# A change to a kernel

A Trainium2 kernel in raw Bass. Each change is traced through the code before it is run; then its result is given, and at the end why.

## The inputs

From the reference program:

~~~python
kernel_name = 'mk_seq_postln_d2_jaxref_r8_f2ff04'
~~~

The reference program's inputs, by name, type and shape:

~~~text
L0_attn_x: float32 [2, 1024, 128]
L0_attn_Wq: float32 [128, 128]
L0_attn_bq: float32 [128]
L0_attn_Wk: float32 [128, 128]
L0_attn_bk: float32 [128]
L0_attn_Wv: float32 [128, 1024]
L0_attn_bv: float32 [1024]
L0_attn_gamma: float32 [128]
L0_attn_beta: float32 [128]
L0_ffn_w1_w: float32 [512, 128]
L0_ffn_w1_s: float32 [512]
L0_ffn_w2_w: float32 [512, 128]
L0_ffn_w2_s: float32 [512]
L0_ffn_h1_w: float32 [512, 512]
L0_ffn_h1_s: float32 [512]
L0_ffn_h2_w: float32 [512, 512]
L0_ffn_h2_s: float32 [512]
L0_ffn_w3_w: float32 [128, 512]
L0_ffn_w3_s: float32 [128]
L1_attn_Wq: float32 [128, 128]
L1_attn_Wk: float32 [128, 128]
L1_attn_Wv: float32 [128, 128]
L1_attn_conv_q: float32 [128, 4]
L1_attn_conv_k: float32 [128, 4]
L1_attn_conv_v: float32 [128, 4]
L1_attn_Wb: float32 [128, 4]
L1_attn_fir_short: float32 [4, 32, 3]
L1_attn_fir_long: float32 [4, 32, 31]
L1_attn_Wg: float32 [128, 4]
L1_attn_bg: float32 [4]
L1_attn_Wl: float32 [128, 12]
L1_attn_bl: float32 [12]
L1_attn_log_temp: float32 [4]
L1_attn_rms_w: float32 [32]
L1_attn_Wo: float32 [128, 128]
L1_ffn_k0: bool [256, 512]
L1_ffn_k1: bool [512, 512]
L1_ffn_k2: bool [512, 128]
L1_ffn_s0: float32 []
L1_ffn_s1: float32 []
L1_ffn_s2: float32 []
~~~

## The kernel

This version passes the check below. Parts that the changes do not touch are left out, as marked.

~~~python
import concourse.bass as bass
from concourse import mybir
from contextlib import ExitStack
F32, F32R, BF16, U8 = mybir.dt.float32, mybir.dt.float32r, mybir.dt.bfloat16, mybir.dt.uint8
ALU = mybir.AluOpType
ACT = mybir.ActivationFunctionType
AX = mybir.AxisListType
P = 128
D = 128
B, S = 2, 1024
NT = B * S // P
GT = 512
GROUPS = B * S // GT
# ... lines 14 to 17 left out
FH = 512
FB = FH // P
LN_EPS = 1e-5
C = 32
CONV, FIRS, FIRL = 4, 3, 31
# ... lines 23 to 41 left out
def program(nc, dr, out_dram, x_dram, q_scratch, k_scratch, ctx):
    def sb(name, shape, dt=F32):
        return ctx.enter_context(nc.sbuf_tensor(name, shape, dt))
    def sem(name):
        return ctx.enter_context(nc.semaphore(name))
    ps = ctx.enter_context(nc.psum_tensor("ps", [P, 8, 512], F32))
    X = sb("X", [P, NT, D])
    ident, ident_bf = sb("ident", [P, P]), sb("ident_bf", [P, P], BF16)
# ... lines 50 to 66 left out
    def sbw(name, shape, dt=F32):
        return ffn_weights.enter_context(nc.sbuf_tensor(name, shape, dt))
# ... lines 69 to 77 left out
    def sb(name, shape, dt=F32):
        return sub.enter_context(nc.sbuf_tensor(name, shape, dt))
# ... lines 80 to 85 left out
    MAXB, RINGB, PVB = 0, 4, 7
# ... lines 87 to 89 left out
    xnT = sb("xnT", [P, 2, GT])
    qsp_first, ksp_first = sb("qsp", [P, 2, 2, GT], F32R), sb("ksp", [P, 2, 2, GT], F32R)
    qsp_last, ksp_last = (w[:, 0:4 * GT].rearrange("p (g a t) -> p g a t", g=2, a=2) for w in (w_hi, w_lo))
    qsp = [qsp_first[:, 0], qsp_first[:, 1], qsp_last[:, 0], qsp_last[:, 1]]
    ksp = [ksp_first[:, 0], ksp_first[:, 1], ksp_last[:, 0], ksp_last[:, 1]]
    qst, kst = sb("qst", [P, STACKS, S], F32R), sb("kst", [P, STACKS, S], F32R)
# ... lines 96 to 100 left out
    prob = sb("prob", [P, PROBS, S])
# ... lines 102 to 104 left out
    sub.close()
    sub = ExitStack()
    def sb3(name, shape, dt=F32):
        return sub.enter_context(nc.sbuf_tensor(name, shape, dt))
    x1t_hi, x1t_lo = sb3("xt_hi", [P, GT], F32R), sb3("xt_lo", [P, GT], F32R)
    hf = sb3("hf", [P, FB, GT])
    h2_hi, h2_lo = sb3("h_hi", [P, 3, FB, GT], F32R), sb3("h_lo", [P, 3, FB, GT], F32R)
    y2_feat = sb3("y_feat", [P, GT])
    mv2, st62, rs2 = sb3("mv2", [P, GROUPS, 4, 2]), sb3("st62", [P, GROUPS, 4, 6]), sb3("rs2", [P, GROUPS, 4])
    sub.close()
    ffn_weights.close()
    sub = ExitStack()
    def sb4(name, shape, dt=F32):
        return sub.enter_context(nc.sbuf_tensor(name, shape, dt))
    def sb_kept(name, shape, dt=F32):
        return ctx.enter_context(nc.sbuf_tensor(name, shape, dt))
    k0, k1, k2 = sb_kept("k0", [P, 2, FH], U8), sb_kept("k1", [P, FB, FH], U8), sb_kept("k2", [P, FB, D], U8)
    sw0 = sb_kept("sw0", [P, FH], F32R)
    s_in, s_out, s_sign = sb_kept("s_in", [P, 3]), sb_kept("s_out", [P, 3]), sb_kept("s_sign", [P, 2])
    s_twice = sb_kept("s_twice", [P, 1])
    XCOLS = S + CONV - 1
    TAPS = FIRL + FIRS
    STEPS = 31
    vtok = sb4("vtok", [P, NT, P])
    sq = sb4("sq", [P, 2, GT])
    gates, mixw = sb4("gates", [P, NT, 8]), sb4("mixw", [P, NT, 12])
    gmax, gsum = sb4("gmax", [P, NT, 4]), sb4("gsum", [P, NT, 4])
    keep_local = sb4("keep_local", [P, NT, 4])
# ... lines 133 to 142 stand in the diff
    filtered = sb4("filtered", [P, 2, 4, GT])
    ka = sb4("ka", [P, NT, 4, 2, C])
    vk = sb4("vk", [P, NT, 4, 2, C])
    low = sb4("low", [P, 4, NT, C])
    xf = sb4("xf", [P, GT])
    x_hi, x_lo = sb4("x_hi4", [P, B, XCOLS], F32R), sb4("x_lo4", [P, B, XCOLS], F32R)
    vpad = sb4("vpad", [P, B, S + FIRL - 1])
    kq = sb4("kq", [P, 2, B * S])
# ... lines 151 to 153 left out
    filtered_tok = filtered[:].rearrange("p k h (n g e) -> p k g n h e", n=4, g=4)
    blend = low[:].rearrange("p h (a n) e -> p (h a) (n e)", a=1)
    osq, oT = (vk[:, 8 * i:8 * i + 4].rearrange("p n h a e -> p (n h a e)").rearrange("p (i t) -> p i t", i=2) for i in range(2))
    mv3, st63, rs3 = mv, st6, rs
    low_dram = nc.dram_tensor("low_dram", (B, 4, 8, 4, C, C), F32, kind="Internal").ap()
    inv_dram = nc.dram_tensor("inv_dram", (B, 4, 8, 4, C, C), F32, kind="Internal").ap()
    def uw(b, r, n, h):
        o = (4 * n + h) * 64
        return inv_flat[r, b].rearrange("p i e -> p (i e)")[:, o:o + 64]
    def rows(ap, g):
        return ap[:, GT * g:GT * g + GT]
    def v_rows(g):
        return vpad[:, g // 2, FIRL - 1 + GT * (g % 2):FIRL - 1 + GT * (g % 2) + GT]
    def heads(ap):
        return ap.rearrange("p (n h e) -> p n h e", h=4, e=C)
    def per_head(ap):
# ... lines 170 to 175 stand in the diff
    sb5("live", [P, LIVE])
    h_hi, h_lo = sb5("h_hi5", [P, 2, FB, GT], F32R), sb5("h_lo5", [P, 2, FB, GT], F32R)
    y_feat = sb5("y_feat5", [P, GT])
    mv4, st64, rs4 = sb5("mv4", [P, GROUPS, 4, 2]), sb5("st64", [P, GROUPS, 4, 6]), sb5("rs4", [P, GROUPS, 4])
    x_hi_flat, x_lo_flat = x_hi[:].rearrange("p b c -> p (b c)"), x_lo[:].rearrange("p b c -> p (b c)")
# ... lines 181 to 186 stand in the diff
        def sem_first(name):
            first_sems.append(sem(name))
            return first_sems[-1]
        x_in = [sem_first(f"x_in{g}") for g in range(GROUPS)]
        ln_weights_in, qk_weights_in, wv_in = sem_first("ln_weights_in"), sem_first("qk_weights_in"), sem_first("wv_in")
        qk_bias_in = sem_first("qk_bias_in")
# ... lines 193 to 204 left out
        pv_done, folded_ready, out_divided, out_added = sem_first("pv_done"), sem_first("folded_ready"), sem_first("out_divided"), sem_first("out_added")
        dve_step, pool_step = sem("dve_step"), sem("pool_step")
# ... lines 207 to 240 left out
        def sem4(name, n=1):
            made = [next(again, None) or sem(f"{name}{i}") for i in range(n)]
            return made if n > 1 else made[0]
        rest_in, signs_in = sem4("rest_in"), sem4("signs_in")
        diag_ready, wo_scaled = sem4("diag_ready"), sem4("wo_scaled")
        xT_psum, xf_ready, xhi_ready, xlo_ready = sem4("x2T_psum"), sem4("xf_ready"), sem4("xhi_ready"), sem4("xlo_ready")
        conv_psum, silu_done = sem4("conv_psum"), sem4("silu_done4")
        gates_psum, gates_biased, gates_exp, beta_ready, mix_done = (sem4("gates_psum"), sem4("gates_biased"), sem4("gates_exp"),
                                                                     sem4("beta_ready"), sem4("mix_done"))
        sq_ready, ss_psum, ln_done, rn_ready, normed = (sem4("sq_ready"), sem4("ss_psum"), sem4("ln_done"), sem4("rn_ready"),
                                                        sem4("qk_normed"))
        vtok_psum, vtok_ready, ktok_psum, ktok_ready, vb_ready, kb_ready = (
            sem4("vtok_psum"), sem4("vtok_ready"), sem4("ktok_psum"), sem4("ktok_ready"), sem4("vb_ready", 2), sem4("kb_ready", 2))
        tri_psum, att_psum, tri_masked, att_ready, low_ready = (sem4("tri_psum"), sem4("att_psum"), sem4("tri_masked"),
# ... lines 255 to 260 stand in the diff
            sem4("uw_psum"), sem4("uw_ready"), sem4("mg_psum"), sem4("m_ready"), sem4("g_ready"), sem4("b_psum"), sem4("b_ready"))
        state_psum, state_ready, o_begun, o_psum = sem4("state_psum"), sem4("state_ready"), sem4("o_begun"), sem4("o_psum")
        local_ready = sem4("local_ready")
        blended, osq_ready, oss_ready, ors_ready, o_scaled = (sem4("blended"), sem4("osq_ready"), sem4("oss_ready"), sem4("ors_ready"),
                                                              sem4("o_scaled"))
        oT_psum, oT_ready, y_psum, stats_ready, rstd_ready, x3_ready = (
            sem4("oT_psum"), sem4("oT_ready"), sem4("y4_psum"), sem4("ln3_stats"), sem4("ln3_rstd"), sem4("x3_ready"))
        o_piece, gated, y4_added = sem4("o_piece"), sem4("o_gated"), sem4("y4_added")
        signs_ready = sem4("signs_ready")
        x3T_psum, x3T_hi, x3T_lo = sem4("x3T_psum"), sem4("x3T_hi"), sem4("x3T_lo")
        hid_psum, hi_ready, lo_ready = sem4("hid5_psum", 2), sem4("h5_hi_ready"), sem4("h5_lo_ready")
        y5_psum, y5_scaled, y5T_psum, y5_added = sem4("y5_psum"), sem4("y5_scaled"), sem4("y5T_psum"), sem4("y5_added")
        stats5_ready, rstd5_ready, out_ready, stored = sem4("ln4_stats"), sem4("ln4_rstd"), sem4("out_ready"), sem4("stored")
        @block.sync
        def _(sp):
# ... lines 276 to 278 left out
            def store_q(g, rows, done):
                b, cols = g // 2, slice(GT * (g % 2), GT * (g % 2) + GT)
                sp.wait_ge(q_lo, g + 1)
                sp.dma_start(q_scratch[b, rows, 0:2, cols], qsp[g][rows].bitcast(F32)).then_inc(done, 16)
                sp.dma_start(q_scratch[b, rows, 2:3, cols], qsp[g][rows, 0:1].bitcast(F32)).then_inc(done, 16)
            def store_k(g, rows, done):
                b, cols = g // 2, slice(GT * (g % 2), GT * (g % 2) + GT)
                sp.wait_ge(k_lo, g + 1)
                sp.dma_start(k_scratch[b, rows, 1:3, cols], ksp[g][rows].bitcast(F32)).then_inc(done, 16)
                sp.dma_start(k_scratch[b, rows, 0:1, cols], ksp[g][rows, 0:1].bitcast(F32)).then_inc(done, 16)
# ... lines 289 to 291 left out
            def load_stacks(h):
                b, p = h // 8, h % STACKS
                rows = slice(DK0 * (h % 8), DK0 * (h % 8) + DK0)
# ... lines 295 to 311 left out
            for r in (48, 112):
                sp.dma_start(kst[r:r + 2, :, :].bitcast(F32), ones_row.rearrange("p (o t) -> p o t", o=1).broadcast_to([2, STACKS, S])).then_inc(ones_in, 16)
# ... lines 314 to 331 left out
            for h in range(NH):
# ... lines 333 to 347 left out
                if h == 7:
                    for i, n in enumerate(CONVS):
                        sp.dma_start(wqkv[:, i, :], dr[f"L1_attn_W{n}"]).then_inc(w4_in, 16)
                        sp.dma_start(tap_rows[:, i, :], dr[f"L1_attn_conv_{n}"].rearrange("(o c) k -> o (c k)", o=1).broadcast_to([P, P * CONV])).then_inc(w4_in, 16)
# ... lines 352 to 355 left out
                if h == 8:
# ... lines 357 to 359 left out
                    for dst, name, n in ((gate_bias[:, 0:4], "bg", 4), (gate_bias[:, 4:16], "bl", 12), (temp[:], "log_temp", 4)):
                        sp.dma_start(dst, dr["L1_attn_" + name].rearrange("(o n) -> o n", o=1).broadcast_to([P, n])).then_inc(w4_in, 16)
# ... lines 362 to 369 left out
            for h in range(4):
                sp.dma_start(rmsw[32 * h:32 * h + 32, :], dr["L1_attn_rms_w"].rearrange("(p o) -> p o", o=1)).then_inc(rest_in, 16)
            sp.dma_start(k0[:], dr["L1_ffn_k0"].rearrange("(a p) n -> p a n", p=P)).then_inc(signs_in, 16)
            sp.dma_start(k1[:], dr["L1_ffn_k1"].rearrange("(a p) n -> p a n", p=P)).then_inc(signs_in, 16)
            sp.dma_start(k2[:], dr["L1_ffn_k2"].rearrange("(a p) n -> p a n", p=P)).then_inc(signs_in, 16)
            for i in range(3):
                sp.dma_start(s_in[:, i:i + 1], dr[f"L1_ffn_s{i}"].rearrange("(o n) -> o n", o=1).broadcast_to([P, 1])).then_inc(signs_in, 16)
            for b in range(B):
                sp.wait_ge(low_ready[b], 2)
                for h in range(4):
# ... lines 380 to 390 stand in the diff
                sp.dma_start(out_tiles[:, 4 * g:4 * g + 4, :], X[:, 4 * g:4 * g + 4, :]).then_inc(stored, 16)
            sp.wait_ge(stored, 16 * GROUPS)
        def invert(engine, eng, link, b):
            eng.wait_ge(low_in[b], 16)
            for j in range(C - 1):
                n, m = j + 1, C - 1 - j
                part = prod[:, b, 0:n, 0:m]
                link(engine.tensor_tensor(part, lp[:, b, j + 1:C, j:j + 1].rearrange("p i o -> p o i").broadcast_to([P, n, m]),
                                          tp[:, b, 0:n, j:j + 1].broadcast_to([P, n, m]), ALU.mult))
                ins = engine.tensor_tensor(tp[:, b, 0:n, j + 1:C], tp[:, b, 0:n, j + 1:C], part, ALU.subtract)
# ... lines 401 to 407 left out
        def times_beta(engine, eng, g):
            for i, ready, done in ((0, vtok_ready, vb_ready), (1, ktok_ready, kb_ready)):
                eng.wait_ge(ready, g + 1)
                for n in range(4):
                    t = 4 * g + n
                    src = vtok[:, t, :].rearrange("p (h e) -> p h e", h=4) if i == 0 else ka[:, t, :, 0, :]
                    last = engine.tensor_tensor(vk[:, t, :, i, :], src,
                                                gates[:, t, 0:4].rearrange("p (h o) -> p h o", o=1).broadcast_to([P, 4, C]), ALU.mult)
                last.then_inc(done[g // 2], 1)
        def triangles_times_beta(engine, eng, g):
            eng.wait_ge(tri_masked, g + 1)
            t = 4 * g
            for h in range(4):
                tri = low[:, h, t:t + 4, :]
                last = engine.tensor_tensor(tri, tri, gates[:, t:t + 4, h:h + 1].broadcast_to([P, 4, C]), ALU.mult)
            last.then_inc(low_ready[g // 2], 1)
        @block.scalar
        def _(act):
            def split_x1(g):
                act.wait_ge(x1T_psum, g + 1)
                nc.scalar.copy(x1t_hi[:], ps[:, 1, :]).then_inc(x1T_hi, 1)
            def silus(g):
                for o in range(FB):
# ... lines 431 to 434 left out
            def gated_hi(g):
                for o in range(FB):
                    act.wait_ge(h_ready, 4 * g + o + 1)
                    nc.scalar.copy(h2_hi[:, 0, o, :], hf[:, o, :]).then_inc(hi2_ready, 1)
            def gelu(g, layer, o):
                act.wait_ge(hid2_psum, 8 * g + 4 * (layer - 1) + o + 1)
                act.wait_ge(lo2_ready, 12 * g + 4 * (layer - 1) + o + 1)
                bank, scale = ps[:, 4 * (layer - 1) + o, :], ffn_scale[:, 1 + layer, o:o + 1]
                nc.scalar.activation(hf[:, o, :], bank, ACT.Gelu, scale=scale)
                nc.scalar.activation(h2_hi[:, layer, o, :], bank, ACT.Gelu, scale=scale).then_inc(hi2_ready, 1)
# ... lines 445 to 449 left out
            def load_x(g):
# ... lines 451 to 453 left out
                nc.scalar.copy(xf[:], ps[:, 0, :]).then_inc(xf_ready, 1)
                cols = slice(CONV - 1 + GT * (g % 2), CONV - 1 + GT * (g % 2) + GT)
                nc.scalar.copy(x_hi[:, g // 2, cols], ps[:, 0, :]).then_inc(xhi_ready, 1)
# ... lines 457 to 463 left out
            def vtok_copy(g):
                act.wait_ge(vtok_psum, g + 1)
                nc.scalar.copy(vtok[:, 4 * g:4 * g + 4, :].rearrange("p n d -> p (n d)"), ps[:, 0, :]).then_inc(vtok_ready, 1)
            def ktok_copy(g):
                act.wait_ge(ktok_psum, g + 1)
                nc.scalar.copy(ka[:, 4 * g:4 * g + 4, :, 0, :], heads(ps[:, 0, :])).then_inc(ktok_ready, 1)
            for dst, src in ((gam, "gamma"), (bet, "beta")):
                act.dma_start(dst[:], dr["L0_attn_" + src].rearrange("(p o) -> p o", o=1)).then_inc(ln_weights_in, 16)
            for dst, src in ((wq, "Wq"), (wk, "Wk")):
                act.dma_start(dst[:], dr["L0_attn_" + src]).then_inc(qk_weights_in, 16)
            for dst, src in ((bq, "bq"), (bk, "bk")):
                act.dma_start(dst[:], dr["L0_attn_" + src].rearrange("(p o) -> p o", o=1)).then_inc(qk_bias_in, 16)
# ... lines 476 to 499 left out
            nc.scalar.copy(bv_all[:], ps[:, BV_BANK, 0:P]).then_inc(bv_spread, 1)
# ... lines 501 to 508 left out
            for i, unit in enumerate(ring_order):
                act.wait_ge(ring_psum, i + 1)
                if unit[0] == "shift":
# ... lines 512 to 514 left out
                    nc.scalar.copy(shift_sb[:, u % 2, :], ps[0:8, RINGB + i % RING, 0:P]).then_inc(ring_done, 1)
                else:
# ... lines 517 to 520 left out
                    nc.scalar.activation(prob[:, n % PROBS, GT * (t % 2):GT * (t % 2) + GT], ps[:, RINGB + i % RING, :], ACT.Exp,
# ... lines 522 to 530 left out
            for g in range(GROUPS):
                for layer in (1, 2):
                    for o in range(FB):
# ... lines 534 to 543 left out
            for g in range(GROUPS):
                for i in range(3):
                    act.wait_ge(conv_psum, 3 * g + i + 1)
# ... lines 547 to 555 left out
                    ktok_copy(g - 1)
                act.wait_ge(gates_biased, g + 1)
                nc.scalar.preload_act_table_set("natural_log_exp_and_others")
                nc.scalar.activation(gates[:, 4 * g:4 * g + 4, :], gates[:, 4 * g:4 * g + 4, :], ACT.Exp, scale=-1.0)
                nc.scalar.activation(mixw[:, 4 * g:4 * g + 4, :], mixw[:, 4 * g:4 * g + 4, :], ACT.Exp).then_inc(gates_exp, 1)
                norms(g, 0)
# ... lines 562 to 584 stand in the diff
                    act.wait_ge(oss_ready, i - 1)
                nc.scalar.activation(osq[:, i % 2, :], blend[:, FINAL[i], :], ACT.Square).then_inc(osq_ready, 1)
            def norms_of_o(i):
                g = FINAL[i]
                act.wait_ge(oss_ready, i + 1)
                nc.scalar.activation(ors[:, g, :], oss[:, g, :], ACT.Ln, scale=1.0 / C, bias=eps_rms[:, 0:1]).then_inc(ln_done, 1)
                act.wait_ge(ln_done, 2 * GROUPS + i + 1)
                nc.scalar.activation(ors[:, g, :], ors[:, g, :], ACT.Exp, scale=-0.5).then_inc(ors_ready, 1)
            def load_oT(i):
# ... lines 594 to 596 left out
                nc.scalar.copy(oT[:, i % 2, :], ps[:, OT_BANK, :]).then_inc(oT_ready, 1)
            def transposed(i):
                act.wait_ge(x3T_psum, i + 1)
                nc.scalar.activation(xt_hi, ps[:, X3T_BANK[i], :], ACT.Copy, scale=s_sign[:, 0:1]).then_inc(x3T_hi, 1)
            def relus(i, layer, blocks):
                for o in blocks:
# ... lines 603 to 616 left out
            relus(0, 0, range(FB))
# ... lines 618 to 627 left out
            relus(1, 0, range(FB))
# ... lines 629 to 640 left out
        def _(pool):
# ... lines 642 to 659 left out
            def sum_heads(src, dst, done):
# ... lines 661 to 663 left out
                nc.gpsimd.tensor_tensor(dst[:].rearrange("p (n o) -> p n o", o=1), n8[:, :, 0:1], n8[:, :, 1:2], ALU.add).then_inc(done, 1)
# ... lines 665 to 672 left out
            def split_shift(u):
# ... lines 674 to 677 left out
                nc.gpsimd.tensor_tensor(nsplit[:, u % 2, 4:8], nmx[:, u % 2, :], nsplit[:, u % 2, 0:4].bitcast(F32),
                                        ALU.subtract).then_inc(shift_split, 1)
            def finish_head(h):
# ... lines 681 to 684 left out
                nc.gpsimd.tensor_tensor(tile, tile, att[:].rearrange("p m e -> p (m e)"), ALU.add).then_inc(out_added, 1)
            def split_weights(i):
                cols = slice(512 * i, 512 * i + 512)
                nc.gpsimd.tensor_copy(w_hi[:, cols], w_raw[:, cols]).then_inc(w_split, 1)
                pool.wait_ge(w_split, 2 * i + 1)
                nc.gpsimd.tensor_tensor(w_lo[:, cols], w_raw[:, cols], w_hi[:, cols].bitcast(F32), ALU.subtract).then_inc(w_split, 1)
            def convolve_weights(i):
# ... lines 692 to 694 left out
                taps = tap_rows[:, i, :].rearrange("p (c k) -> p k c", k=CONV)
# ... lines 696 to 698 left out
            def split_convolved(i):
# ... lines 700 to 702 left out
                nc.gpsimd.tensor_tensor(wc_lo[:, i], wc_full, wc_hi[:, i].bitcast(F32), ALU.subtract).then_inc(wc_ready, 1)
# ... lines 704 to 707 left out
            def make_masks(h):
                q = slice(32 * h, 32 * h + 32)
                link(nc.gpsimd.memset(head_ones[q, q], 1.0))
                link(nc.gpsimd.tensor_copy(eye32[q, :], ident[q, q]))
# ... lines 712 to 747 left out
            pool.wait_ge(cleared, 1)
            link(nc.gpsimd.memset(xf[:, 0:2 * (CONV - 1)], 0.0))
            for b in range(B):
                link(nc.gpsimd.tensor_copy(x_hi[:, b, 0:CONV - 1], xf[:, 0:CONV - 1]))
                link(nc.gpsimd.tensor_copy(x_lo[:, b, 0:CONV - 1], xf[:, 0:CONV - 1]))
            nc.gpsimd.memset(vpad[:, :, 0:FIRL - 1], 0.0).then_inc(padded, 1)
# ... lines 754 to 760 stand in the diff
            nc.gpsimd.tensor_tensor(fir_diag[:, 0:FIRL, :], eye.broadcast_to([P, FIRL, C]),
                                    fir_l[:].rearrange("p (t o) -> p t o", o=1).broadcast_to([P, FIRL, C]), ALU.mult)
            nc.gpsimd.tensor_tensor(fir_diag[:, FIRL:TAPS, :], eye.broadcast_to([P, FIRS, C]),
                                    fir_s[:].rearrange("p (t o) -> p t o", o=1).broadcast_to([P, FIRS, C]), ALU.mult).then_inc(diag_ready, 1)
            nc.gpsimd.tensor_scalar(wo1[:], wo1[:], rmsw[:, 0:1], None, ALU.mult).then_inc(wo_scaled, 1)
            for g in range(2):
# ... lines 767 to 769 left out
            invert(nc.gpsimd, pool, link, 0)
            pool.wait_ge(signs_in, 16 * 6)
            link(nc.gpsimd.tensor_scalar(s_sign[:, 0:2], s_in[:, 0:2], 0.0, 2.0, ALU.is_ge, ALU.mult))
            link(nc.gpsimd.tensor_scalar(s_sign[:, 0:2], s_sign[:, 0:2], -1.0, None, ALU.add))
            link(nc.gpsimd.tensor_tensor(s_out[:, 0:2], s_in[:, 0:2], s_sign[:, 0:2], ALU.mult))
            link(nc.gpsimd.tensor_scalar(s_out[:, 2:3], s_in[:, 2:3], 8.0, None, ALU.mult))
# ... lines 776 to 786 stand in the diff
                                               vtok[:, 4 * g:4 * g + 4, :].rearrange("p n (h e) -> p n h e", h=4),
# ... lines 788 to 793 stand in the diff
                nc.gpsimd.tensor_tensor(v4, v4, filtered_tok[:, 1, g], ALU.add).then_inc(local_ready, 1)
            def rstd(i, stats, mvt, rst, ready):
                g = FINAL[i]
                pool.wait_ge(stats, i + 1)
                link(nc.gpsimd.tensor_scalar(rst[:, g, :], mvt[:, g, :, 1], LN_EPS, None, ALU.add))
                nc.gpsimd.tensor_tensor(rst[:, g, :], rst[:, g, :], neg_half[:, 0:4], ALU.pow).then_inc(ready, 1)
# ... lines 800 to 805 left out
        def _(dve):
# ... lines 807 to 816 left out
            def normalise_rows2(g, rstd, ready, mvt, rst):
                dve.wait_ge(rstd, g + 1)
                for n in range(4):
                    tile = X[:, 4 * g + n, :]
                    last = nc.vector.tensor_scalar(tile, tile, mvt[:, g, n, 0:1], rst[:, g, n:n + 1], ALU.subtract, ALU.mult)
                last.then_inc(ready, 1)
            def split_x1(g):
                dve.wait_ge(x1T_hi, g + 1)
                nc.vector.tensor_tensor(x1t_lo[:], ps[:, 1, :], x1t_hi[:].bitcast(F32), ALU.subtract).then_inc(x1T_lo, 1)
            def gate_up(g, o):
                dve.wait_ge(gate_silu, 4 * g + o + 1)
                dve.wait_ge(up_psum, 4 * g + o + 1)
                nc.vector.scalar_tensor_tensor(hf[:, o, :], ps[:, 4 + o, :], ffn_scale[:, 1, o:o + 1], hf[:, o, :],
                                               ALU.mult, ALU.mult).then_inc(h_ready, 1)
            def rest(g, layer, o):
                dve.wait_ge(hi2_ready, 12 * g + 4 * layer + o + 1)
                nc.vector.tensor_tensor(h2_lo[:, layer, o, :], hf[:, o, :], h2_hi[:, layer, o, :].bitcast(F32), ALU.subtract).then_inc(lo2_ready, 1)
            def add_y(g):
                dve.wait_ge(y2T_psum, g + 1)
                x4 = X[:, 4 * g:4 * g + 4, :].rearrange("p n d -> p (n d)")
                nc.vector.tensor_tensor(x4, x4, ps[:, 6, :], ALU.add).then_inc(y2_added, 1)
            def split_x(g):
                dve.wait_ge(xhi_ready, g + 1)
                cols = slice(CONV - 1 + GT * (g % 2), CONV - 1 + GT * (g % 2) + GT)
                nc.vector.tensor_tensor(x_lo[:, g // 2, cols], ps[:, 0, :], x_hi[:, g // 2, cols].bitcast(F32), ALU.subtract).then_inc(xlo_ready, 1)
            def square(g, i):
# ... lines 843 to 846 left out
                nc.vector.tensor_tensor(sq[:, i, :], t, t, ALU.mult).then_inc(sq_ready, 1)
            def normalise(g, i):
                dve.wait_ge(rn_ready, 2 * g + i + 1)
                t = rows((ks, qs)[i], g)
                nc.vector.tensor_tensor(t, t, rn[:, i, :], ALU.mult).then_inc(normed, 1)
            def gate_logits(g):
# ... lines 853 to 866 left out
                nc.vector.tensor_tensor(logits, logits, gm.rearrange("p (a o) -> p a o", o=1).broadcast_to([P, 16, 3]),
                                        ALU.subtract).then_inc(gates_biased, 1)
# ... lines 869 to 873 left out
            def masks(g):
# ... lines 875 to 879 left out
                nc.vector.tensor_tensor(low[:, :, n4, :], tri[:, 0], mask4(low_mask), ALU.mult).then_inc(tri_masked, 1)
                nc.vector.tensor_tensor(ka[:, n4, :, 1, :].rearrange("p n h e -> p h n e"), tri[:, 1], mask4(up_mask),
                                        ALU.mult).then_inc(att_ready, 1)
            def x_stats(g):
# ... lines 884 to 890 left out
                nc.vector.tensor_scalar(rs[:, g, :], mv[:, g, :, 1], LN_EPS, None, ALU.add).then_inc(x_stats_ready, 1)
# ... lines 892 to 899 left out
            def rest_q(g):
                dve.wait_ge(q_hi, g + 1)
                nc.vector.scalar_tensor_tensor(qsp[g][:, 1, :], ps[:, Q_BANK[g], :], bq[:, 0:1], qsp[g][:, 0, :].bitcast(F32),
                                               ALU.add, ALU.subtract).then_inc(q_lo, 1)
            def rest_k(g):
                dve.wait_ge(k_hi, g + 1)
                nc.vector.scalar_tensor_tensor(ksp[g][:, 1, :], ps[:, K_BANK[g], :], bk[:, 0:1], ksp[g][:, 0, :].bitcast(F32),
                                               ALU.add, ALU.subtract).then_inc(k_lo, 1)
# ... lines 908 to 913 left out
            def values(g):
                b, half = g // 2, g % 2
                dve.wait_ge(v_psum, g + 1)
                nc.vector.tensor_tensor(vp[:, 8 * b:8 * b + 8, 4 * half:4 * half + 4, 0:DK0],
                                        ps[:, V_BANK, :].rearrange("p (t h e) -> p h t e", t=4, e=DK0),
                                        bv_all[:].rearrange("p (h o e) -> p h o e", o=1, e=DK0).broadcast_to([P, 8, 4, DK0]), ALU.add).then_inc(v_ready, 1)
# ... lines 920 to 931 left out
            def row_max(u, j):
# ... lines 933 to 936 left out
                pair = ps[:, MAXB + 2 * (s % 2):MAXB + 2 * (s % 2) + 2, :].rearrange("p c t -> p (c t)")
                nc.vector.tensor_reduce(nmx[:, u % 2, j:j + 1], pair, AX.X, ALU.max, negate=True).then_inc(max_done, 1)
# ... lines 939 to 1037 left out
            gs = gsum[:].rearrange("p n h -> p (n h)")
            nc.vector.tensor_scalar(keep_local[:], gates[:, :, 4:8], -1.0, 1.0, ALU.mult, ALU.add)
            link(nc.vector.tensor_reduce(gs, logits, AX.X, ALU.add))
            link(nc.vector.reciprocal(gs, gs))
            link(nc.vector.tensor_tensor(gs, gs, keep_local[:].rearrange("p n h -> p (n h)"), ALU.mult))
            nc.vector.tensor_tensor(logits, logits, gs.rearrange("p (a o) -> p a o", o=1).broadcast_to([P, 4 * NT, 3]),
# ... lines 1044 to 1060 stand in the diff
                n4 = slice(4 * g, 4 * g + 4)
                for k in range(2):
                    part = filtered_tok[:, k, g]
                    last = nc.vector.tensor_tensor(part, part, per_head(mixw[:, n4, 2 - k:12:3]), ALU.mult)
                last.then_inc(weighted, 1)
            dve.wait_ge(signs_in, 16 * 6)
            nc.vector.tensor_tensor(sw0[:], k0[:, 0, :], k0[:, 1, :], ALU.subtract)
            dve.wait_ge(fir_tok_ready, 8)
# ... lines 1069 to 1074 left out
            def blend_global(i):
                g = FINAL[i]
                dve.wait_ge(o_psum, i // 2 + 1)
                for a in range(2):
                    src = ps[:, 4 + 2 * (i // 2):6 + 2 * (i // 2), 256 * a + P * (i % 2):256 * a + P * (i % 2) + P]
                    last = nc.vector.tensor_tensor(heads(blend[:, g, :])[:, :, 2 * a:2 * a + 2, :], src.rearrange("p k (n e) -> p n k e", e=C),
                                                   per_head(gates[:, 4 * g:4 * g + 4, 4:8])[:, :, 2 * a:2 * a + 2, :], ALU.mult)
                last.then_inc(gated, 1)
            def blend_local(i):
# ... lines 1084 to 1086 left out
                nc.vector.tensor_tensor(blend[:, g, :], blend[:, g, :], vtok[:, 4 * g:4 * g + 4, :].rearrange("p n d -> p (n d)"), ALU.add).then_inc(blended, 1)
            def sum_squares(i):
                g = FINAL[i]
                dve.wait_ge(osq_ready, i + 1)
                nc.vector.tensor_reduce(oss[:, g, :], osq[:, i % 2, :].rearrange("p (a e) -> p a e", e=C), AX.X, ALU.add).then_inc(oss_ready, 1)
            def scale_o(i):
# ... lines 1093 to 1095 left out
                nc.vector.tensor_tensor(b3, b3, ors[:, g, :].rearrange("p (a o) -> p a o", o=1).broadcast_to([P, 16, C]), ALU.mult).then_inc(o_scaled, 1)
            def add_y4(i):
# ... lines 1098 to 1100 left out
                nc.vector.tensor_tensor(x4, x4, ps[:, Y4_BANK, :], ALU.add).then_inc(y4_added, 1)
# ... lines 1102 to 1121 left out
            def transposed(i):
                dve.wait_ge(x3T_hi, i + 1)
                nc.vector.scalar_tensor_tensor(xt_lo, ps[:, X3T_BANK[i], :], s_sign[:, 0:1], xt_hi.bitcast(F32), ALU.mult, ALU.subtract).then_inc(x3T_lo, 1)
            def rests(i, layer, blocks):
                for o in blocks:
                    dve.wait_ge(hi_ready, 8 * i + 4 * layer + o + 1)
                    nc.vector.scalar_tensor_tensor(h_lo[:, layer, o, :], ps[:, 4 * layer + o, :], 0.0, h_hi[:, layer, o, :].bitcast(F32),
                                                   ALU.max, ALU.subtract).then_inc(lo_ready, 1)
            def add_y5(i):
# ... lines 1131 to 1133 left out
                nc.vector.tensor_tensor(x4, x4, ps[:, 6, :], ALU.add).then_inc(y5_added, 1)
# ... lines 1135 to 1138 left out
            dve.wait_ge(b_ready, B)
            for j in range(STEPS):
                added = bc[:, :, j % 4, j // 4, :]
                if j == 0:
                    nc.vector.tensor_copy(state[:, 1], added).then_inc(state_ready, 1)
                else:
                    dve.wait_ge(state_psum, j)
                    nc.vector.tensor_tensor(state[:, j + 1], ps[:, j % 2, 0:B * C].rearrange("p (b e) -> p b e", b=B), added,
                                            ALU.add).then_inc(state_ready, 1)
# ... lines 1148 to 1208 left out
        def _(pe):
# ... lines 1210 to 1254 left out
            def transposes(g):
                pe.wait_ge(x2_ready, max(g + 1, 2))
                pe.wait_ge(cleared, 1)
                if g >= 3:
                    pe.wait_ge(ktok_ready, g - 2)
# ... lines 1260 to 1262 left out
            def conv(g, i):
# ... lines 1264 to 1269 left out
                bank = ps[:, (1, 2, 1)[i], :]
                for t in range(CONV):
                    cols = slice(GT * (g % 2) + t, GT * (g % 2) + t + GT)
# ... lines 1273 to 1276 left out
                last.then_inc(conv_psum, 1)
# ... lines 1278 to 1291 left out
            def v_to_tokens(g):
# ... lines 1293 to 1295 left out
                if g == GROUPS - 1:
                    pe.wait_ge(ktok_ready, g)
                for n in range(4):
                    t = 4 * g + n
                    off = FIRL - 1 + P * (t % 8)
# ... lines 1301 to 1312 left out
            def triangles(g):
                pe.wait_ge(normed, 2 * g + 2)
                if g >= 1:
                    pe.wait_ge(tri_masked, g)
                    pe.wait_ge(att_ready, g)
# ... lines 1318 to 1371 left out
            def row_scores(u, j):
# ... lines 1373 to 1378 left out
                bank = MAXB + 2 * (s % 2)
# ... lines 1380 to 1382 left out
            def shift_to_rows(u):
# ... lines 1384 to 1387 left out
                nc.tensor.transpose(ps[0:8, RINGB + i % RING, 0:P], nsplit[:, u % 2, :].bitcast(F32), ident[:]).then_inc(ring_psum, 1)
# ... lines 1389 to 1492 left out
                if g >= 1:
                    triangles(g - 1)
                conv(g, 2)
                if g >= 1:
                    k_to_tokens(g - 1)
                sums(g, 1)
# ... lines 1499 to 1570 stand in the diff
                        f, c = slice(32 * h, 32 * h + 32), (h + i) % 4
                        last = nc.tensor.matmul(o_region(b, n, c, h), qs[f, chunk(8 * b + n, c)], state[f, 4 * n + c, b, :], start=False,
                                                stop=True, skip_group_check=True)
                return last
            pe.wait_ge(g_ready, B)
            pe.wait_ge(m_ready, B)
            pe.wait_ge(b_ready, B)
            def o_to_features(i, tiles):
# ... lines 1579 to 1582 left out
                for n in tiles:
                    last = nc.tensor.transpose(ps[:, OT_BANK, P * n:P * n + P], blend[:, g, P * n:P * n + P], ident[:])
# ... lines 1585 to 1595 left out
            for j in range(1, STEPS):
                n, c = j // 4, j % 4
                pe.wait_ge(state_ready, j)
                for b in range(B):
                    for h in range(4):
                        f = slice(32 * h, 32 * h + 32)
                        last = nc.tensor.matmul(ps[f, j % 2, C * b:C * b + C], mt[f, b, c, n, :], state[f, j, b, :], start=True, stop=True)
# ... lines 1603 to 1660 left out
            pe.wait_ge(signs_ready, 2)
# ... lines 1662 to 1710 left out
~~~

## The check

Each version is built for the chip and then run in the instruction-level simulator with its race detector on. The run must end, and the outputs must be finite and agree with the reference within bounds. A version can fail by a data race, a semaphore race, a deadlock, NaN or inf, wrong values, a read of memory that it has not written, or a refusal by the build. The simulator fills memory that was never written with NaN and refuses most reads of bytes that still belong to an earlier tile. The race detector takes semaphore waits and drains, with what follows from them, as order. Queue order serves between TensorE's matmuls and transposes, except in the row-tile case below; on another engine it does not order a compute instruction's write after an earlier compute instruction's read, whatever the distance. It also counts as data races, when nothing orders them, two engines on one PSUM bank and 32-partition quadrant, reads included; two matmuls from different row tiles of one tiling mode into one bank and quadrant; and two Pool instructions in which different Q7 cores both read or both write the same 16 partitions, the cores being counted from each operand's start partition. A wait on an engine's compute instruction covers its earlier compute instructions. Most reads of SBUF or PSUM bytes last written under another tensor's name are refused, padding included.

## Change 1, to the kernel above

~~~diff
--- before.py
+++ after.py
@@ -133,10 +133,10 @@
     wo1 = sb4("wo1", [P, P])
     oss, ors = sb4("oss", [P, GROUPS, 16]), sb4("ors", [P, GROUPS, 16])
     fir_s, fir_l = sb4("fir_s", [P, FIRS]), sb4("fir_l", [P, FIRL])
-    rmsw = sb4("rmsw", [P, 1])
-    LIVE = NT * P + 2 * GT + NT * 32 + P + GROUPS * 32 + TAPS + 1
+    rmsw, zero = sb4("rmsw", [P, 1]), sb4("zero", [P, 1])
+    LIVE = NT * P + 2 * GT + NT * 32 + P + GROUPS * 32 + TAPS + 2
     inv_flat = sb4("inv_flat", [P, B, 3, C * C])
-    tT = sb4("tT", [P, B, C, C])
+    tT0 = sb4("tT0", [P, 32, 2 * C])
     fir_diag = sb4("fir_diag", [P, TAPS, C])
     mt = sb4("mt", [P, B, 4, 8, C])
     state = sb4("state", [P, 33, B, C])
@@ -170,6 +170,17 @@
         return ap.rearrange("p n (h o) -> p n h o", o=1).broadcast_to([P, ap.shape[1], 4, C])
     FINAL = (0, 2, 1, 3)
     sub.close()
+    blocks = ExitStack()
+    def sb_blocks(name, shape, dt=F32):
+        return blocks.enter_context(nc.sbuf_tensor(name, shape, dt))
+    sb_blocks("below_state", [P, LIVE + 6 * C * C + 2 * C * C + TAPS * C + 2 * C * C])
+    tT1 = sb_blocks("tT1", [P, 32, 2 * C])
+    sb_blocks("below_x", [P, B * C + 4 * S + 4 * S + 4 * S + 2 * S + GT])
+    kd0 = sb_blocks("kd0", [P, 8, 4, 2, 2, C])
+    sb_blocks("below_v", [P, 4 * XCOLS - 4 * S])
+    kd1 = sb_blocks("kd1", [P, 8, 4, 2, 2, C])
+    blocks.close()
+    tT, kd = (tT0, tT1), (kd0, kd1)
     last_stage = ExitStack()
     def sb5(name, shape, dt=F32):
         return last_stage.enter_context(nc.sbuf_tensor(name, shape, dt))
@@ -181,6 +192,7 @@
     sw1 = x_hi_flat[:, 0:FB * FH].rearrange("p (k n) -> p k n", k=FB)
     sw2 = x_lo_flat[:, 0:FB * D].rearrange("p (k n) -> p k n", k=FB)
     xt_hi, xt_lo = x_lo_flat[:, GT:2 * GT], x_lo_flat[:, 2 * GT:3 * GT]
+    FIR_BANK, MG_BANK = (4, 0), (4, 0)
     OT_BANK, Y4_BANK, X3T_BANK = 2, 3, (2, 1, 1, 1)
     with nc.Block() as block:
         first_sems = []
@@ -255,6 +267,7 @@
                                                                 sem4("att_ready"), sem4("low_ready", 2))
         low_stored, low_in, inv_ready, inv_stored, inv_in = (sem4("low_stored", 2), sem4("low_in", 2), sem4("inv_ready", 2),
                                                              sem4("inv_stored", 2), sem4("inv_in", 2))
+        tT_zeroed, state_zeroed, kd_zeroed, kd_in = sem4("tT_zeroed"), sem4("state_zeroed"), sem4("kd_zeroed", 2), sem4("kd_in", 2)
         fir_psum, fir_copied, fir_tok_psum, fir_tok_ready = sem4("fir_psum"), sem4("fir_copied"), sem4("fir_tok_psum"), sem4("fir_tok_ready")
         weighted = sem4("weighted")
         uw_psum, uw_ready, mg_psum, m_ready, g_ready, b_psum, b_ready = (
@@ -380,11 +393,20 @@
                     sp.dma_start(low_dram[b, h].rearrange("n c t e -> (c t) n e"), low[:, h, 8 * b:8 * b + 8, :]).then_inc(low_stored[b], 16)
                 sp.wait_ge(low_stored[b], 64)
                 sp.dma_start(lp[:, b], low_dram[b].rearrange("h n c t e -> (h n c) t e")).then_inc(low_in[b], 16)
+            sp.wait_ge(tT_zeroed, 1)
             for b in range(B):
+                sp.wait_ge(kd_zeroed[b], 1)
+                sp.wait_ge(ktok_ready, 2 * b + 2)
+                sp.wait_ge(att_ready, 2 * b + 2)
+                for c in range(4):
+                    r = slice(32 * c, 32 * c + 32)
+                    sp.dma_start(kd[b][r, :, :, :, c % 2, :], ka[r, 8 * b:8 * b + 8]).then_inc(kd_in[b], 16)
                 sp.wait_ge(inv_ready[b], 1)
                 sp.dma_start(inv_dram[b].rearrange("h n c e i -> (h n c) e i"), tp[:, b]).then_inc(inv_stored[b], 16)
                 sp.wait_ge(inv_stored[b], 16)
-                sp.dma_start(tT[:, b], inv_dram[b].rearrange("h n c e i -> (c e) (h n) i")).then_inc(inv_in[b], 16)
+                for c in range(4):
+                    r = slice(32 * c, 32 * c + 32)
+                    sp.dma_start(tT[b][r, :, C * (c % 2):C * (c % 2) + C], inv_dram[b].rearrange("h n c e i -> c e (h n) i")[c]).then_inc(inv_in[b], 16)
             out_tiles = out_dram.rearrange("(n p) d -> p n d", p=P)
             for i, g in enumerate(FINAL):
                 sp.wait_ge(out_ready, i + 1)
@@ -562,23 +584,33 @@
                 norms(g, 1)
             vtok_copy(GROUPS - 1)
             ktok_copy(GROUPS - 1)
-            for k in range(2):
-                act.wait_ge(fir_psum, k + 1)
+            nc.scalar.copy(kd0[:].rearrange("p n h a d e -> p (n h a d e)"), zero[:].broadcast_to([P, 32 * 4 * C])).then_inc(kd_zeroed[0], 1)
+            def copy_filtered(k):
+                act.wait_ge(fir_psum, 2 - k)
                 for h in range(4):
-                    nc.scalar.copy(filtered[:, k, h, :], ps[:, 4 * k + h, :]).then_inc(fir_copied, 1)
-            for k in range(2):
+                    nc.scalar.copy(filtered[:, k, h, :], ps[:, FIR_BANK[k] + h, :]).then_inc(fir_copied, 1)
+            def copy_filtered_tokens(k):
                 for h in range(4):
-                    act.wait_ge(fir_tok_psum, 4 * k + h + 1)
-                    nc.scalar.copy(filtered[:, k, h, :], ps[:, 4 * k + h, :]).then_inc(fir_tok_ready, 1)
-            for b in range(B):
+                    act.wait_ge(fir_tok_psum, 4 * (1 - k) + h + 1)
+                    nc.scalar.copy(filtered[:, k, h, :], ps[:, FIR_BANK[k] + h, :]).then_inc(fir_tok_ready, 1)
+            def copy_uw(b):
                 act.wait_ge(uw_psum, b + 1)
                 for k in range(4):
                     last = nc.scalar.copy(inv_flat[:, b].rearrange("p i e -> p (i e)")[:, 512 * k:512 * k + 512], ps[:, k, :])
                 last.then_inc(uw_ready, 1)
+            def copy_b(b):
                 act.wait_ge(b_psum, b + 1)
                 for c in range(4):
                     last = nc.scalar.copy(bc[:, b, c].rearrange("p n e -> p (n e)"), ps[:, c, 0:256])
                 last.then_inc(b_ready, 1)
+            copy_filtered(1)
+            copy_filtered_tokens(1)
+            copy_filtered(0)
+            copy_uw(0)
+            copy_filtered_tokens(0)
+            copy_b(0)
+            copy_uw(1)
+            copy_b(1)
             def squares(i):
                 act.wait_ge(blended, i + 1)
                 if i >= 2:
@@ -754,7 +786,9 @@
             for g in range(1, GROUPS):
                 rstd2(g, stats2_ready, rstd2_ready, mv2, rs2)
             pool.wait_ge(y2T_psum, GROUPS)
-            link(nc.gpsimd.memset(state[:, 0], 0.0))
+            link(nc.gpsimd.memset(zero[:], 0.0))
+            link(nc.gpsimd.memset(tT0[:], 0.0))
+            nc.gpsimd.memset(tT1[:], 0.0).then_inc(tT_zeroed, 1)
             start_inverse(nc.gpsimd, link, 0)
             pool.wait_ge(rest_in, 16 * 7)
             eye = eye32[:].rearrange("p (o e) -> p o e", o=1)
@@ -776,11 +810,8 @@
             link(nc.gpsimd.tensor_tensor(s_out[:, 2:3], s_out[:, 2:3], s_out[:, 0:1], ALU.mult))
             link(nc.gpsimd.tensor_tensor(s_out[:, 2:3], s_out[:, 2:3], s_out[:, 1:2], ALU.mult))
             link(nc.gpsimd.tensor_scalar(s_twice[:], s_sign[:, 1:2], 2.0, None, ALU.mult))
-            pool.wait_ge(conv_psum, 3 * GROUPS)
-            for k in range(FB):
-                last = nc.gpsimd.tensor_scalar(sw1[:, k, :], k1[:, k, :], s_twice[:, 0:1], s_sign[:, 1:2], ALU.mult, ALU.subtract)
-            last.then_inc(signs_ready, 1)
-            nc.gpsimd.tensor_scalar(sw2, k2[:], 2.0, -1.0, ALU.mult, ALU.add).then_inc(signs_ready, 1)
+            pool.wait_ge(fir_psum, 2)
+            nc.gpsimd.memset(kd1[:], 0.0).then_inc(kd_zeroed[1], 1)
             pool.wait_ge(mix_done, 1)
             for g in FINAL:
                 last = nc.gpsimd.tensor_tensor(vtok[:, 4 * g:4 * g + 4, :].rearrange("p n (h e) -> p n h e", h=4),
@@ -788,6 +819,14 @@
                                                per_head(mixw[:, 4 * g:4 * g + 4, 0:12:3]), ALU.mult)
             link(last)
             for i, g in enumerate(FINAL):
+                if i == 2:
+                    pool.wait_ge(uw_psum, B)
+                    nc.gpsimd.memset(state[:, 0], 0.0).then_inc(state_zeroed, 1)
+                    pool.wait_ge(o_begun, 1)
+                    for k in range(FB):
+                        last = nc.gpsimd.tensor_scalar(sw1[:, k, :], k1[:, k, :], s_twice[:, 0:1], s_sign[:, 1:2], ALU.mult, ALU.subtract)
+                    last.then_inc(signs_ready, 1)
+                    nc.gpsimd.tensor_scalar(sw2, k2[:], 2.0, -1.0, ALU.mult, ALU.add).then_inc(signs_ready, 1)
                 v4 = vtok[:, 4 * g:4 * g + 4, :].rearrange("p n (h e) -> p n h e", e=C)
                 pool.wait_ge(weighted, i + 1)
                 link(nc.gpsimd.tensor_tensor(v4, v4, filtered_tok[:, 0, g], ALU.add))
@@ -1044,17 +1083,18 @@
                                     ALU.mult).then_inc(mix_done, 1)
             invert(nc.vector, dve, link, 1)
             def transitions(b):
-                view = "p (n a e) -> p n a e"
                 dve.wait_ge(mg_psum, b + 1)
+                def product(c, a):
+                    pair = ps[:, MG_BANK[b] + 2 * (c // 2):MG_BANK[b] + 2 * (c // 2) + 2, :].rearrange("p k (n x) -> p (k n) x", x=4 * C)
+                    o = 2 * C * a + C * (c % 2)
+                    return pair[:, :, o:o + C]
                 for c in range(4):
-                    src = ps[:, c, :].rearrange(view, n=8, a=2)
                     last = nc.vector.tensor_tensor(mt[:, b, c], eye32[:].rearrange("p (o e) -> p o e", o=1).broadcast_to([P, 8, C]),
-                                                   src[:, :, 0, :], ALU.subtract)
+                                                   product(c, 0), ALU.subtract)
                 last.then_inc(m_ready, 1)
                 for c in range(4):
-                    src = ps[:, c, :].rearrange(view, n=8, a=2)
                     q = qs[:, S * b:S * b + S].rearrange("p (n c t) -> p c n t", n=8, c=4)[:, c]
-                    last = nc.vector.tensor_tensor(q, q, src[:, :, 1, :], ALU.subtract)
+                    last = nc.vector.tensor_tensor(q, q, product(c, 1), ALU.subtract)
                 last.then_inc(g_ready, 1)
             def weigh(i):
                 g = FINAL[i]
@@ -1499,72 +1539,93 @@
             v_to_tokens(GROUPS - 1)
             triangles(GROUPS - 1)
             k_to_tokens(GROUPS - 1)
-            def filter_values(k):
-                for t in range((FIRL, FIRS)[k]):
+            def filter_values(k, taps):
+                for t in taps:
                     for i in range(16):
                         h, g = i % 4, (i + i // 4) % 4
                         f = slice(32 * h, 32 * h + 32)
                         off = GT * (g % 2) + (0, FIRL - FIRS)[k] + t
-                        last = nc.tensor.matmul(ps[32 * g:32 * g + 32, 4 * k + h, :], fir_diag[f, (0, FIRL)[k] + t, :], vpad[f, g // 2, off:off + GT],
+                        last = nc.tensor.matmul(ps[32 * g:32 * g + 32, FIR_BANK[k] + h, :], fir_diag[f, (0, FIRL)[k] + t, :], vpad[f, g // 2, off:off + GT],
                                                 start=(t == 0), stop=(t == (FIRL, FIRS)[k] - 1), skip_group_check=True)
-                last.then_inc(fir_psum, 1)
+                return last
             def filtered_to_tokens(k):
                 for h in range(4):
-                    pe.wait_ge(fir_copied, 4 * k + h + 1)
+                    pe.wait_ge(fir_copied, 4 * (1 - k) + h + 1)
                     for n in range(4):
-                        last = nc.tensor.transpose(ps[:, 4 * k + h, P * n:P * n + P], filtered[:, k, h, P * n:P * n + P], ident[:])
+                        last = nc.tensor.transpose(ps[:, FIR_BANK[k] + h, P * n:P * n + P], filtered[:, k, h, P * n:P * n + P], ident[:])
                     last.then_inc(fir_tok_psum, 1)
             pe.wait_ge(diag_ready, 1)
             pe.wait_ge(ktok_ready, GROUPS)
             pe.wait_ge(ln_done, 2 * GROUPS)
             pe.wait_ge(gates_biased, GROUPS)
-            filter_values(0)
+            filter_values(1, range(FIRS)).then_inc(fir_psum, 1)
             pe.wait_ge(att_ready, GROUPS)
-            filter_values(1)
-            filtered_to_tokens(0)
+            filter_values(0, range(8))
             filtered_to_tokens(1)
-            def per_chunk(cols, lhs, rhs, place):
+            filter_values(0, range(8, FIRL)).then_inc(fir_psum, 1)
+            def pair(p):
+                return slice(64 * p, 64 * p + 64)
+            def times_inverse(b):
+                pe.wait_ge(inv_in[b], 4 * 16)
+                pe.wait_ge(vb_ready[b], 2)
+                pe.wait_ge(kb_ready[b], 2)
+                for n in range(8):
+                    for h in range(4):
+                        for p in range(2):
+                            r = pair(p)
+                            last = nc.tensor.matmul(ps[r, n // 2, (4 * (n % 2) + h) * 64:(4 * (n % 2) + h) * 64 + 64], tT[b][r, 8 * h + n, :],
+                                                    vk[r, 8 * b + n, h].rearrange("p a e -> p (a e)"), start=True, stop=True)
+                last.then_inc(uw_psum, 1)
+            def inputs_of_state(b):
+                pe.wait_ge(uw_ready, b + 1)
                 for n in range(8):
                     for i in range(16):
-                            c, h = i % 4, (i + i // 4) % 4
-                            r = slice(32 * c, 32 * c + 32)
-                            bank, o = place(n, c)
-                            last = nc.tensor.matmul(ps[32 * h:32 * h + 32, bank, o:o + cols], lhs(r, n, h), rhs(r, n, h), start=True, stop=True)
-                return last
-            def o_region(b, n, c, h):
+                        c, h = i % 4, (i + i // 4) % 4
+                        r = slice(32 * c, 32 * c + 32)
+                        last = nc.tensor.matmul(ps[32 * h:32 * h + 32, c, C * n:C * n + C], ka[r, 8 * b + n, h, 0, :], uw(b, r, n, h)[:, 0:32],
+                                                start=True, stop=True)
+                last.then_inc(b_psum, 1)
+            def transition_products(b):
+                pe.wait_ge(kd_in[b], 4 * 16)
+                for n in range(8):
+                    for p in range(2):
+                        r = pair(p)
+                        for h in range(4):
+                            last = nc.tensor.matmul(ps[32 * h:32 * h + 32, MG_BANK[b] + 2 * p + n // 4, 4 * C * (n % 4):4 * C * (n % 4) + 4 * C],
+                                                    uw(b, r, n, h)[:, 32:64], kd[b][r, n, h].rearrange("p a d e -> p (a d e)"), start=True, stop=True)
+                last.then_inc(mg_psum, 1)
+            def o_place(b, n, h):
                 o = 256 * (h // 2) + P * b + C * (n % 4)
-                return ps[32 * c:32 * c + 32, 4 + 2 * (n // 4) + h % 2, o:o + C]
+                return 4 + 2 * (n // 4) + h % 2, slice(o, o + C)
             def begin_outputs(b):
                 for n in range(8):
                     for h in range(4):
-                        for c in range(4):
-                            r = slice(32 * c, 32 * c + 32)
-                            last = nc.tensor.matmul(o_region(b, n, c, h), ka[r, 8 * b + n, h, 1, :], uw(b, r, n, h)[:, 0:32],
+                        bank, cols = o_place(b, n, h)
+                        for p in range(2):
+                            r = pair(p)
+                            last = nc.tensor.matmul(ps[r, bank, cols], kd[b][r, n, h, 1].rearrange("p d e -> p (d e)"), uw(b, r, n, h)[:, 0:32],
                                                     start=(b == 0 and n % 4 == 0 and h < 2), stop=False, skip_group_check=True)
                 last.then_inc(o_begun, 1)
+            pe.wait_ge(fir_tok_ready, 4)
+            times_inverse(0)
+            filtered_to_tokens(0)
+            inputs_of_state(0)
             pe.wait_ge(fir_tok_ready, 8)
-            for b in range(B):
-                pe.wait_ge(inv_in[b], 16)
-                pe.wait_ge(vb_ready[b], 2)
-                pe.wait_ge(kb_ready[b], 2)
-                if b:
-                    pe.wait_ge(g_ready, b)
-                for n in range(8):
-                    for h in range(4):
-                        for c in range(4):
-                            r = slice(32 * c, 32 * c + 32)
-                            last = nc.tensor.matmul(ps[r, n // 2, (4 * (n % 2) + h) * 64:(4 * (n % 2) + h) * 64 + 64],
-                                                    tT[r, b, 8 * h + n, :], vk[r, 8 * b + n, h].rearrange("p a e -> p (a e)"),
-                                                    start=True, stop=True)
-                last.then_inc(uw_psum, 1)
-                pe.wait_ge(uw_ready, b + 1)
-                per_chunk(32, lambda r, n, h: ka[r, 8 * b + n, h, 0, :], lambda r, n, h: uw(b, r, n, h)[:, 0:32],
-                          lambda n, c: (c, 32 * n)).then_inc(b_psum, 1)
-                pe.wait_ge(b_ready, b + 1)
-                per_chunk(64, lambda r, n, h: uw(b, r, n, h)[:, 32:64], lambda r, n, h: ka[r, 8 * b + n, h].rearrange("p a e -> p (a e)"),
-                          lambda n, c: (c, 64 * n)).then_inc(mg_psum, 1)
-                begin_outputs(b)
+            transition_products(0)
+            pe.wait_ge(b_ready, 1)
+            times_inverse(1)
+            pe.wait_ge(m_ready, 1)
+            pe.wait_ge(g_ready, 1)
+            begin_outputs(0)
+            inputs_of_state(1)
+            pe.wait_ge(b_ready, 2)
+            transition_products(1)
+            begin_outputs(1)
             pe.wait_ge(o_begun, B)
+            pe.wait_ge(state_zeroed, 1)
+            def o_region(b, n, c, h):
+                bank, cols = o_place(b, n, h)
+                return ps[32 * c:32 * c + 32, bank, cols]
             def outputs(n, i):
                 for b in range(B):
                     for h in range(4):
~~~

### Trace

1. The hunks in order.
 - Allocation: adds `zero`, raises LIVE by 1, and replaces `tT` by `tT0` [P,32,64].
 - Overlay `blocks`: adds `tT1`, `kd0` and `kd1`; `FIR_BANK` and `MG_BANK` are both (4, 0).
 - Semaphores: adds `tT_zeroed`, `state_zeroed`, `kd_zeroed`(2) and `kd_in`(2).
 - SP: four diagonal copies of `ka` into `kd[b]`, and four of the inverse into `tT[b]`.
 - ACT: zeroes `kd0` from `zero`, and its evacuations are reordered.
 - Pool: memsets `zero`, `tT0`, `tT1`, later `kd1`; `state[:,0]`, `sw1` and `sw2` move to i == 2.
 - DVE: `transitions` reads the new bank layout.
 - PE: FIR order is reversed, and K=64 pair matmuls replace some K=32 ones.

2. Where do the overlays fall? The named small tensors sum to LIVE = 2048+1024+512+128+128+34+2 = 3876 words. After inv_flat 6144, tT0 2048, fir_diag 34·32 = 1088 and mt 2048, word 15204 starts `state`. `tT1` has 2048 words, inside state's 2112. `below_x` skips the last 64 words, filtered, ka, vk, low and xf, so `kd0` (4096) sits in x_hi/x_lo (4108). `below_v` is 12, so `kd1` covers vpad (2108) and 1988 words of `kq`. If small tensors are padded, the bases slip a few dozen bytes onto the tails of mt, xf and x_lo, which are not live then. No live neighbour is hit. The placement of `ks`, `qs` and `bc` is left out.

3. Does zeroing `kd0` overtake x_hi/x_lo reads? ACT issues it after `ktok_copy(GROUPS - 1)`, which waits for ktok_psum 4. PE reaches `k_to_tokens(GROUPS - 1)` after the last conv, and conv needs DVE's x_lo. That wait covers the older readers.

4. `kd1`: Pool waits `fir_psum` 2, which PE increments on the last FIR matmul. All vpad reads and all PE reads of keys precede it. SP waits `kd_zeroed[b]`, `ktok_ready` 2 then 4, and `att_ready` 2 then 4 before copying. PE waits `kd_in[b]` 64 = four DMAs of 16. For c = 0..3 the slots c%2 form 2×2 block diagonals; the other halves keep zeros. Sound.

5. `tT`: SP waits `tT_zeroed` 1, then writes columns 0:32 or 32:64 for each c; PE waits `inv_in` 64. Pool writes `state[:,0]` after `uw_psum` 2, when tT1's reads are finished, and PE waits `state_zeroed`. DVE writes state[1] after b_ready 2, which follows ACT's wait on b_psum 2, later than uw_psum 2. `sw1`/`sw2` overwrite kd0 after o_begun 1; PE has then finished both kd0 reads. The bytes are rewritten under x_hi/x_lo before later reads.

6. PSUM banks. The first FIR (k=1) fills banks 0-3 and ACT waits fir_psum 1; k=0 fills 4-7 and ACT waits 2. fir_copied runs 1..4 then 5..8, as does fir_tok_psum. times_inverse(0) enters banks 0-3 after fir_tok_ready 4. inputs_of_state(0) waits uw_ready 1. transition_products(0) enters 4-7 after fir_tok_ready 8. times_inverse(1) waits b_ready 1; begin_outputs(0) waits m_ready and g_ready 1; transition_products(1) waits b_ready 2. Every handover closes.

7. Row tiles. In times_inverse and begin_outputs, p=0 writes quadrants 0-1 and p=1 writes quadrants 2-3. In transition products p=0 uses banks base+0,1 and p=1 uses base+2,3. inputs_of_state gives each row tile c its own bank. No two row tiles share a bank and quadrant. begin_outputs sets start at n=0 and n=4 with h=0,1: first touches of banks 4,5,6,7. No partial sum is cleared.

8. Values. Product a, chunk c lands at 128·(n%4)+64a+32(c%2) in bank base+2(c//2)+n//4. DVE's `o = 2*C*a + C*(c%2)` and its bank pair agree, for n = 0, 3 and 7 alike.

9. Deadlock? ACT order: fir1, tok1, fir0, uw0, tok0, b0, uw1, b1. PE produces them in the same order. Pool at i == 2 waits uw_psum 2 and o_begun 1; PE needs neither local_ready nor signs_ready before those. SP's b=1 copy needs fir_psum 2, which does not need b=0's inverse. DVE's order between weigh and transitions is left out, but nothing printed closes a cycle.

10. Who orders `zero` before ACT? Pool writes it with `link(nc.gpsimd.memset(zero[:], 0.0))` after `pool.wait_ge(y2T_psum, GROUPS)`. ACT reads it in `nc.scalar.copy(kd0..., zero[:].broadcast_to(...)).then_inc(kd_zeroed[0], 1)` with no wait attached. `tT_zeroed` would cover it, but only SP waits on that.

11. Is there an indirect chain? ACT's nearest wait is ktok_psum 4 from PE. PE reached that through x2_ready, normed, tri_masked and the conv semaphores. x2_ready goes through DVE to Pool's rstd2 for g=3, which precedes the memset in Pool's order, so it does not cover it. Pool's later signals before its wait for `fir_psum` 2 are diag_ready, wo_scaled, vb_ready, kb_ready, low_ready and inv_ready. PE waits `diag_ready` only after `k_to_tokens(GROUPS - 1)`, whose increment already releases ACT. The printed users of the others are also later, or sit on SP. ACT's own `gates_biased` and `rn` path comes from DVE, PE and itself. Some lines in those functions are left out, yet none printed supplies the edge. The Trainium skill states in its architecture page that engines run in parallel and synchronise only through semaphores, so the long elapsed time is not order.

12. Forecast. The overlays, banks and block-diagonal arithmetic close. The one access left open is ACT's read of `zero` against Pool's memset, unordered on every schedule by the printed lines. Since the memset normally lands much earlier, values would be right and the race detector would be first to object. A left-out wait could still close it.

Verdict before the run: it fails with a data race (chance of passing: 36 in 100).

### Result

The version failed with a data race.

~~~text
RaceCondition: Single-core race (core 0)
READ(zero) without proper synchronization with prior op WRITE(zero) which is Pool instruction #202, but this READ is only synchronized with Pool instructions through #201.
Prior Instruction I-2102 :  PL Memset wait:S[yT_psum]>=4 out=[dt.float32@zero_set:[[1, 128], [1, 1]]] mode=Const constant=0  update:S[pool_step]++1
Current Instruction I-1525 : ACT TensorCopy out=[dt.float32@kd0_set:[[4096, 128], [1, 4096]]] in=[dt.float32@zero_set:[[1, 128], [0, 4096]]]  update:S[folded_ready]++1
~~~

## Trying a fix

Step 10 found this fault. The READ is ACT's I-1525, the copy into `kd0`; the WRITE is Pool's #202, I-2102, the memset of `zero`, while ACT is ordered only through #201. ACT needs a wait on `tT_zeroed`, whose increment follows that memset.

~~~diff
--- before.py
+++ after.py
@@ -585,4 +585,5 @@
             vtok_copy(GROUPS - 1)
             ktok_copy(GROUPS - 1)
+            act.wait_ge(tT_zeroed, 1)
             nc.scalar.copy(kd0[:].rearrange("p n h a d e -> p (n h a d e)"), zero[:].broadcast_to([P, 32 * 4 * C])).then_inc(kd_zeroed[0], 1)
             def copy_filtered(k):
~~~

`tT_zeroed` rises on the memset of `tT1`, which follows the memset of `zero` on Pool, so the wait covers both. It is incremented once, so SP's wait for 1 is undisturbed. Pool reaches it from `y2T_psum` without needing ACT's copy, so no cycle appears. The remaining risk is a second fault that this race hid, likely among the left-out placements under `kd1`, such as `bc`. Chance of passing: 72 in 100.

The patched version passed the check.

The run confirms that the added wait cures the fault; the patched version was not run on a chip. The wait also covers the memsets of `tT0` and `tT1`, which the copy does not need, so ACT gives up zeroing `kd0` beside them. The same wait could stand before `vtok_copy(GROUPS - 1)` (not run). The forecast's risk around `bc` was a guess at left-out lines, and the check showed no fault there.

## Why change 1 failed

The deciding rule comes from the check's statement: between two engines only semaphore waits and drains, with what follows from them, count as order, and a wait on an engine's compute instruction covers its earlier compute instructions. Before the change Pool zeroed `state[:, 0]` in that place, and its reader PE was covered by `pe.wait_ge(diag_ready, 1)`, a later Pool signal.

A chip has no such order either: if Pool were late, `kd0` would take old bytes into halves that must be zero, and unless those bytes were zero the products taken from it would be wrong. The memset probably lands long before the read, so harm on a given run is possible rather than certain (not run).

The trace in hindsight. Steps 10 and 11 decided it, and they hold. The doubt in step 12 that a left-out wait might close the race is settled: none does. Steps 2 and 11 rested partly on left-out lines: the placement of `ks`, `qs` and `bc`, and the bodies of several functions.

To carry over. When a change makes one engine read bytes that another engine writes, find a wait of the reader, before the read, that reaches that write, directly or through the waits of other engines. A semaphore that only SP waits on, as `tT_zeroed` was here, orders a compute engine only if that engine in turn waits on something that follows SP's wait.
